# A change to a kernel

A Trainium2 kernel in raw Bass. Each change is traced through the code before it is run; then its result is given, and at the end why.

## The inputs

The reference program's inputs, by name, type and shape:

~~~text
x: float32 [4, 512, 128]
ctx_1024: float32 [4, 77, 128]
L0_xattn_Wq: float32 [128, 128]
L0_xattn_bq: float32 [128]
L0_xattn_Wk: float32 [128, 128]
L0_xattn_bk: float32 [128]
L0_xattn_Wv: float32 [128, 128]
L0_xattn_bv: float32 [128]
L0_xattn_Wo: float32 [128, 128]
L0_xattn_bo: float32 [128]
L0_ffn_w_router: float32 [8, 128]
L0_ffn_Wg: float32 [8, 256, 128]
L0_ffn_Wu: float32 [8, 256, 128]
L0_ffn_Wd: float32 [8, 128, 256]
L0_ffn_sg: float32 [256, 128]
L0_ffn_su: float32 [256, 128]
L0_ffn_sd: float32 [128, 256]
L1_attn_W_qkv: float32 [384, 128]
L1_xattn_ln_media_w: float32 [128]
L1_xattn_ln_media_b: float32 [128]
L1_xattn_ln_lat_w: float32 [128]
L1_xattn_ln_lat_b: float32 [128]
L1_xattn_Wq: float32 [128, 1024]
L1_xattn_bq: float32 [1024]
L1_xattn_Wkv: float32 [128, 2048]
L1_xattn_bkv: float32 [2048]
L1_xattn_Wout: float32 [1024, 128]
L1_xattn_bout: float32 [128]
L1_ffn_cn_w1: float32 [128, 128]
L1_ffn_cn_b1: float32 [128]
L1_ffn_cn_w2: float32 [128, 64]
L1_ffn_cn_b2: float32 [64]
L1_ffn_cn_w3: float32 [64, 32]
L1_ffn_cn_b3: float32 [32]
L1_ffn_cn_w4: float32 [32, 1]
L1_ffn_cn_b4: float32 [1]
L1_ffn_gc_w1: float32 [128, 64]
L1_ffn_gc_b1: float32 [64]
L1_ffn_gc_w2: float32 [64, 32]
L1_ffn_gc_b2: float32 [32]
L1_ffn_gc_w3: float32 [32, 1]
L1_ffn_gc_b3: float32 [1]
L1_ffn_adaptive_range: float32 [1]
~~~

## The kernel

This version passes the check below. Parts that the changes do not touch are left out, as marked.

~~~python
from contextlib import ExitStack
import concourse.bass as bass
from concourse import mybir
F32 = mybir.dt.float32
F32R = mybir.dt.float32r
U32 = mybir.dt.uint32
ACT = mybir.ActivationFunctionType
ALU = mybir.AluOpType
AX = mybir.AxisListType
P = 128
B, S, D = 4, 512, 128
NT = S // P
TILES = B * NT
CK = 77
NH = 16
DH = D // NH
# ... lines 17 to 22 stand in the diff
KB = (KEYS + P - 1) // P
E, HID = 8, 256
EXPERTS = E + 1
HB = HID // P
CYCLES = 3
CHUNKS = (NH * CK + P - 1) // P
HG = 4
HPG = NH // HG
# ... lines 31 to 89 left out
        for kind, b in between0(tt):
# ... lines 91 to 106 left out
def lane_v_tasks():
# ... lines 108 to 111 left out
        for kind, b in between0(tt):
# ... lines 113 to 120 left out
    t += [("kv", 0), ("kv", 1)] + [("oD", 0, h) for h in range(2)]
# ... lines 122 to 125 left out
            t += [("twist", c, b)]
    t += [("back", b) for b in range(B - 2, B)]
    return {key: n for n, key in enumerate(t)}
# ... lines 129 to 134 stand in the diff
NORM_STEPS = {(p, slot): (i, b) for p, b in LAT_STEPS.items() for i, slot in enumerate((1, 3, 4, 6))}
def step_tasks(p):
    t = {}
    if p + 2 < PAIRS:
        t[0], t[3], t[5] = [("Q", p + 2)], [("K", p + 2)], [("Kt", p + 2)]
# ... lines 140 to 157 stand in the diff
    if p in LAT_STEPS:
        t.setdefault(9, []).append(("latT", LAT_STEPS[p]))
    return t
def splits(tasks, slot):
    now = [(key, 0) for key in tasks.get(slot, []) if key[0] in ("Q", "K", "Kt")]
    return ([(key, 1) for key in tasks.get(slot - 1, []) if key[0] in ("Q", "K")] + now
            + [(key, 1) for key, _ in now if key[0] == "Kt"])
# ... lines 165 to 171 stand in the diff
        for slot in range(SLOTS):
            t += step_tasks(p).get(slot, [])
    return {key: n for n, key in enumerate(t + EPILOGUE)}
PJ = proj_tasks()
def decoder(nc, x, ctx, wq0, bq0, wk0, bk0, wv0, bv0, wo0, bo0, w_router, w_g, w_u, w_d, s_g, s_u, s_d, w_qkv,
# ... lines 177 to 179 left out
    with es:
        def sb(name, shape, dt=F32):
            return es.enter_context(nc.sbuf_tensor(name, shape, dt))
        def sem(name):
            return es.enter_context(nc.semaphore(name))
# ... lines 185 to 192 left out
        BIG = sb("BIG", [P, 6656])
# ... lines 194 to 203 left out
        ident = sb("ident", [P, P])
# ... lines 205 to 251 left out
        KVB = sb("KVB", [P, B, D + NH])
        qa_at = (nc.sbuf_base + 31) // 32 * 32
        QA = [[sb(f"QA{r}{h}", [P, S], F32R) for h in range(2)] for r in range(3)]
        KA = [[sb(f"KA{r}{h}", [P, KEYS_PAD], F32R) for h in range(2)] for r in range(3)]
        QB = [[sb(f"QB{r}{h}", [P, S], F32R) for h in range(2)] for r in range(3)]
        KBt = [[sb(f"KB{r}{h}", [P, KEYS_PAD], F32R) for h in range(2)] for r in range(3)]
        mxm = sb("mxm", [P, 2, 2, NT])
# ... lines 259 to 269 stand in the diff
            return nc.alloc_sbuf_tensor_at(name, shape, F32R, offset=at)
        UPHI = over("UPHI", reg_at, [P, 2, EXPERTS * HB, P])
        UPLO = over("UPLO", vxa_at, [P, 2, EXPERTS * HB, P])
        XHI = over("XHI", reg_at + 4 * (6400 - 2 * S), [P, 2, S])
        XLO = over("XLO", xt_at, [P, B, S])
        WQHI, WQLO = over("WQHI", big_at + 4 * 5184, [P, INNER]), over("WQLO", wq1_at, [P, INNER])
        MEDHI, MEDLO = over("MEDHI", big_at + 4 * 6208, [P, B, KEYS_PAD - S]), over("MEDLO", medt_at, [P, B, KEYS_PAD - S])
        WKVHI, WKVLO = over("WKVHI", big_at + 4 * 3072, [P, 2 * INNER]), over("WKVLO", reg_at + 4 * (6400 - 2 * INNER), [P, 2 * INNER])
        LATHI, LATLO = over("LATHI", x_odd_at, [P, B, S]), over("LATLO", xt_at, [P, B, S])
        DG = Y[:].rearrange("p b t d -> p b (t d)")
        RBv = BIG[:, 0:2048].rearrange("p (b n) -> p b n", b=B)
        EX = BIG[:, 2048:6144].rearrange("p (r t n) -> p r t n", r=2, t=NT)
        GX = REG[:, 0:1024].rearrange("p (r n) -> p r n", r=2)
        SM = BIG[:, 0:2 * NH * CK].rearrange("p (r n) -> p r n", r=2)
# ... lines 284 to 286 left out
        ctxn = vflat[0:CK, 3 * NW + 2048 + 2 * B * CK:3 * NW + 2048 + 2 * B * CK + B * D].rearrange("p (b d) -> p b d", b=B)
        KBD = nc.alloc_sbuf_tensor_at("KBD", [P, B, HPG, CK], F32, offset=qa_at)
        VBD = nc.alloc_sbuf_tensor_at("VBD", [P, CHUNKS, B, 3 * (DH + 1)], F32, offset=qa_at + 4 * B * HPG * CK)
        bv1b = BIG[:, 5120:5120 + NHP * P].rearrange("p (c n) -> p c n", c=NHP)
        C0, C0T = Y, XT
        SG = BIG[:, 0:2048].rearrange("p (r n) -> p r n", r=4)
        HX = BIG[:, 2048:5120].rearrange("p (r k n) -> p r k n", r=3, k=HB)
        QD = X_EVEN[:].rearrange("p (b t) n -> p b t n", b=B)
        KD = Y
        VXv = vflat[:, 3 * NW:3 * NW + B * NT * (D + 1)].rearrange("p (b t n) -> p b t n", b=B, t=NT)
        SQ = vflat[:, 3 * NW + B * NT * (D + 1):3 * NW + B * NT * (D + 1) + 2 * NT * D].rearrange("p (a t n) -> p a t n", a=2, t=NT)
        NSQ = 2 * NT * NH
        sums_at = 3 * NW + B * NT * (D + 1) + 2 * NT * D
        SSQ = [vflat[:, sums_at + NSQ * b:sums_at + NSQ * b + NSQ] for b in range(B - 1)] + [BIG[:, 6520:6520 + NSQ]]
# ... lines 301 to 307 stand in the diff
        H1 = BIG[:, 0:2048].rearrange("p (b n) -> p b n", b=B)
        H2 = BIG[:, 2048:4096].rearrange("p (b n) -> p b n", b=B)
        H3 = BIG[:, 4096:6144].rearrange("p (b n) -> p b n", b=B)
        TH = REG[:, 0:2048].rearrange("p (b n) -> p b n", b=B)
        CP = REG[:, 2048:4096].rearrange("p (b n) -> p b n", b=B)
        PS = es.enter_context(nc.psum_tensor("PS", [P, 8, 512], F32))
        def bank_a(n):
            return PS[:, 4 + n % 2, :]
        def bank_v(n):
            return PS[:, 6 + n % 2, :]
        x_in = [sem(f"x_in{b}") for b in range(B)]
        ctx_in, w0_in, moe_in, qkv_in, perc_in, cn_in, wkv_in = (sem(n) for n in ("ctx_in", "w0_in", "moe_in", "qkv_in", "perc_in", "cn_in", "wkv_in"))
        consts = sem("consts")
        a_full, a_free, v_full, v_free = (sem(n) for n in ("a_full", "a_free", "v_full", "v_free"))
        var_ready, rstd_ready, x_ready = sem("var_ready"), sem("rstd_ready"), sem("x_ready")
        dve_seq, act_seq = sem("dve_seq"), sem("act_seq")
        sq_ready, ss_ready, rn_ready, diag_ready = (sem(n) for n in ("sq_ready", "ss_ready", "rn_ready", "diag_ready"))
        dots_ready, sim_ready, exp_ready = sem("dots_ready"), sem("sim_ready"), sem("exp_ready")
        xr_ready = sem("xr_ready")
        wide_hi, wide_lo, lathi_ready, latlo_ready, med_ready = (sem(n) for n in ("wide_hi", "wide_lo", "lathi_ready", "latlo_ready", "med_ready"))
        uphi_ready, uplo_ready, xhi_ready, xlo_ready = (sem(n) for n in ("uphi_ready", "uplo_ready", "xhi_ready", "xlo_ready"))
        vbd_in, bv1_ready, setup_done = (sem(n) for n in ("vbd_in", "bv1_ready", "setup_done"))
        s0_ready, s0_sub, p0_ready = (sem(n) for n in ("s0_ready", "s0_sub", "p0_ready"))
        dl_ready, etop_ready = sem("dl_ready"), sem("etop_ready")
        g_ready, u_ready, silu_ready, h_ready = (sem(n) for n in ("g_ready", "u_ready", "silu_ready", "h_ready"))
        vx_ones, sqq_ready, ssq_ready, lnorm_ready, pow_ready, qkn_ready, spe_ready, sp_ready, kvb_ready = (
            sem(n) for n in ("vx_ones", "sqq_ready", "ssq_ready", "lnorm_ready", "pow_ready", "qkn_ready", "spe_ready", "sp_ready", "kvb_ready"))
        pj_full, pj_free, hi_ready, twin_ready = (sem(n) for n in ("pj_full", "pj_free", "hi_ready", "twin_ready"))
# ... lines 336 to 341 stand in the diff
        WIDE = ([(wq1s[:, 512 * n:512 * n + 512], WQHI[:, 512 * n:512 * n + 512], WQLO[:, 512 * n:512 * n + 512]) for n in range(2)]
                + [(MEDT[:], MEDHI[:], MEDLO[:])]
# ... lines 344 to 353 stand in the diff
                sp.dma_start(XS["0"][:, NT * b:NT * b + NT, :], x[b].rearrange("(t p) d -> p t d", p=P)).then_inc(x_in[b], 16)
            sp.dma_start(ctx_sb[:], ctx.rearrange("b k d -> k b d")).then_inc(ctx_in, 16)
# ... lines 356 to 372 left out
            sp.dma_start(b1s[:, 1, :], bkv1[:, 0:NHP]).then_inc(perc_in, 16)
            sp.dma_start(b1s[:, 2, :], bkv1[:, NHP:2 * NHP]).then_inc(perc_in, 16)
# ... lines 375 to 387 left out
            sp.wait_ge(v_free, LV["v0",] + 1)
# ... lines 389 to 393 left out
            for p in range(PAIRS):
                r = p % 3
                sp.wait_ge(pj_free, PJ["c", p] + 1)
# ... lines 397 to 405 left out
        def _(pool):
            pool.memset(ident[:], 0.0).then_inc(consts, 1)
# ... lines 408 to 421 left out
            pool.affine_select(out=hmask[:], in_=hmask[:], compare_op=ALU.is_ge, fill=0.0, base=0,
                               pattern=[[-DH, NH]], channel_multiplier=1).then_inc(consts, 1)
            pool.wait_ge(consts, 15)
            pool.affine_select(out=hmask[:], in_=hmask[:], compare_op=ALU.is_ge, fill=0.0, base=DH - 1,
                               pattern=[[DH, NH]], channel_multiplier=-1).then_inc(consts, 1)
# ... lines 427 to 431 left out
            def settled(ins):
                setup[0] += 1
                ins.then_inc(setup_done, 1)
                pool.wait_ge(setup_done, setup[0])
# ... lines 436 to 461 left out
            pool.wait_ge(v_free, LV["cb0",] + 1)
            def residual0(b):
                pool.wait_ge(a_full, LA["xT", "B", b] + 1)
                pool.tensor_tensor(xtile("A", b), xtile("A", b), CB0[:].unsqueeze(1).broadcast_to([P, NT, D]), ALU.add).then_inc(xr_ready, 1)
            for b in range(B - 1):
                residual0(b)
            def split_x(b):
                pool.wait_ge(xhi_ready, b + 1)
                pool.wait_ge(v_full, LV["router", b] + 1)
# ... lines 471 to 494 left out
            def invert(b):
                pool.wait_ge(ssq_ready, b + 1)
                pool.tensor_tensor(SSQ[b], SSQ[b], half_neg[:, 0:1].broadcast_to([P, NSQ]), ALU.pow).then_inc(pow_ready, 1)
# ... lines 498 to 509 left out
            rstd(("D", 0))
            rstd(("lat", 0))
            split_lat(0)
# ... lines 513 to 519 stand in the diff
                for h in range(2):
                    own, other = slice(DW * h, DW * h + DW), slice(DW * (1 - h), DW * (1 - h) + DW)
                    pool.wait_ge(hi_ready, 6 * p + {"Q": 0, "K": 2, "Kt": 4}[kind] + h + 1)
                    if kind == "Q":
                        dst, src = QB[r][h][own, :], QA[r][h][own, :]
                    elif kind == "K":
                        dst, src = KA[r][h][other, 0:S], KA[r][h][own, 0:S]
                    else:
                        dst, src = KA[r][h][other, S:KEYS_PAD], KA[r][h][own, S:KEYS_PAD]
                    pool.tensor_copy(dst, src.bitcast(F32)).then_inc(twin_ready, 1)
                    pool.wait_ge(twin_ready, 6 * p + {"Q": 0, "K": 2, "Kt": 4}[kind] + h + 1)
            def residual1(b):
                pool.wait_ge(x_ready, LN["lat", b] + 1)
                pool.tensor_tensor(xtile("D", b), xtile("D", b), CB1[:].unsqueeze(1).broadcast_to([P, NT, D]), ALU.add).then_inc(xr_ready, 1)
                pool.wait_ge(xr_ready, B + b + 1)
            def rstd_alone(key):
                rstd(key)
                pool.wait_ge(rstd_ready, LN[key] + 1)
# ... lines 538 to 546 stand in the diff
                for slot in range(SLOTS):
                    for key in step_tasks(p).get(slot, []):
                        if key[0] in ("Q", "K", "Kt"):
                            twins(key)
                    if p in LAT_STEPS:
                        if slot == 1:
                            rstd_alone(("D", LAT_STEPS[p]))
                        elif slot == 4:
                            rstd_alone(("lat", LAT_STEPS[p]))
                        elif slot == 8:
# ... lines 557 to 567 left out
        def _(act):
# ... lines 569 to 596 left out
            def exp0(tt):
                act.wait_ge(s0_sub, tt + 1)
                act.activation(SM[:, tt % 2, :], SM[:, tt % 2, :], ACT.Exp, scale=SCALE_N).then_inc(p0_ready, 1)
            def exp_top(b):
                act.wait_ge(dl_ready, b + 1)
                act.activation(etop[:, b, :], dl[:, b, :], ACT.Exp).then_inc(etop_ready, 1)
# ... lines 603 to 615 left out
            for tt in range(TILES):
                if tt >= 2:
                    act.wait_ge(v_full, LV["pv0", tt - 2] + 1)
# ... lines 619 to 663 left out
            for n in range(B * EXPERTS * HB):
# ... lines 665 to 667 left out
                act.activation(SG[:, n % 4, :], PS[:, n % 2, :], ACT.Silu).then_inc(silu_ready, 1)
# ... lines 669 to 678 left out
                if n == HB * EXPERTS + 2:
                    act.wait_ge(v_full, LV["cb1",] + 1)
# ... lines 681 to 688 left out
            def soft_exp(b):
                act.wait_ge(qkn_ready, b + 1)
                act.activation(QD[:, b], QD[:, b], ACT.Exp).then_inc(spe_ready, 1)
                act.activation(KD[:, b], KD[:, b], ACT.Exp).then_inc(spe_ready, 1)
            def soft_ln(b):
                act.wait_ge(spe_ready, 2 * b + 2)
                act.activation(QD[:, b], QD[:, b], ACT.Ln, bias=ones[:, 0:1])
                act.activation(KD[:, b], KD[:, b], ACT.Ln, bias=ones[:, 0:1]).then_inc(sp_ready, 1)
            def latents(b):
# ... lines 698 to 703 stand in the diff
                soft_ln(b)
            last = B - 1
            evac(("qT", 0), QTD[:, 0, :])
            evac(("qT", 1), QTD[:, 1, :])
            act.wait_ge(v_full, LV["down", B - 1, E] + 1)
# ... lines 709 to 714 left out
            act.activation(SSQ[last], SSQ[last], ACT.Ln, scale=LN_SCALE).then_inc(act_seq, 1)
            act.wait_ge(act_seq, 1)
            act.activation(SSQ[last], SSQ[last], ACT.Exp, scale=-0.5, bias=lnb[:]).then_inc(lnorm_ready, 1)
# ... lines 718 to 720 left out
            def hi(key, h):
                kind, p = key
                r, hp = p % 3, p % NHP
                n = PJ[key]
                own = slice(DW * h, DW * h + DW)
                act.wait_ge(pj_full, n + 1)
                if p >= 3 and kind == "Q" and h == 0:
                    act.wait_ge(sw_ready, SLOTS * (p - 2))
                if kind == "Q":
                    dst, width, bias = QA[r][h][own, :], S, b1s[own, 0, hp:hp + 1]
                elif kind == "K":
                    dst, width, bias = KA[r][h][own, 0:S], S, b1s[own, 1, hp:hp + 1]
                else:
                    dst, width, bias = KA[r][h][own, S:KEYS_PAD], KEYS_PAD - S, b1s[own, 1, hp:hp + 1]
                act.activation(dst, PS[own, 6 + n % 2, 0:width], ACT.Identity, bias=bias).then_inc(hi_ready, 1)
# ... lines 736 to 741 stand in the diff
                        hi(key, h)
                elif key[0] == "soft":
# ... lines 744 to 747 left out
                elif key[0] == "qT":
                    evac(key, QTD[:, key[1], :])
            for p in range(STEPS):
                tasks = step_tasks(p)
                for slot in range(SLOTS):
                    g = SLOTS * p + slot
                    j = slot % KB
                    rows = min(P, KEYS - P * j)
                    act.wait_ge(sw_ready, g + 1)
                    if g >= 4:
                        act.wait_ge(pv_ready, g - 3)
# ... lines 759 to 766 stand in the diff
            act.wait_ge(cn_in, N_CN)
            global_layers = ((gact1[:], 64, ACT.Gelu, 1.0 / S, gnb[0:64, 0:1]), (gact2[:], 32, ACT.Gelu, 1.0, gnb[0:32, 1:2]),
# ... lines 769 to 771 left out
            for c, group, layer in [(c, group, layer) for c in range(CYCLES) for group in coupling_groups(c) for layer in range(4)]:
                dst, func, scale, bias = layers[layer]
                for b in group:
# ... lines 775 to 778 left out
                    evac(("cn", c, layer, b), dst[:, b, :], func=func, scale=scale, bias=bias)
                if c == 0 and layer < 3:
                    if layer == 2:
                        act.wait_ge(coef_ready, 1)
                    gdst, rows, func, scale, bias = global_layers[layer]
                    evac(("gn", layer), gdst, rows=rows, cols=B, func=func, scale=scale, bias=bias)
        @block.vector
        def _(dve):
            count = [0]
            def link(ins):
                count[0] += 1
                ins.then_inc(dve_seq, 1)
                dve.wait_ge(dve_seq, count[0])
# ... lines 792 to 815 left out
            for b in range(B):
                dve.wait_ge(rn_ready, b + 1)
                dve.tensor_tensor(DG[:, b, :].rearrange("p (t n) -> p t n", t=NT), ident[:].unsqueeze(1).broadcast_to([P, NT, P]),
                                  rn[:, NT * b:NT * b + NT].unsqueeze(2).broadcast_to([P, NT, P]), ALU.mult).then_inc(diag_ready, 1)
            def sims(b):
                for j in range(NT):
# ... lines 822 to 826 left out
                    if b >= 2:
                        dve.wait_ge(v_full, LV["oA", b - 2] + 1)
                    dve.tensor_tensor(EX[:, b % 2, j, :], PS[:, j, :], GX[:, n % 2, :], ALU.mult).then_inc(sim_ready, 1)
            def out_a(b):
# ... lines 831 to 834 left out
                dve.wait_ge(v_full, n + 1)
# ... lines 836 to 842 left out
            def context0():
                n = LV["k0",]
                dve.wait_ge(v_full, n + 1)
# ... lines 846 to 851 left out
                dve.wait_ge(v_full, n + 1)
                dve.tensor_copy(v0x[:, :, :, 0:DH], bank_v(n)[0:CK, :].rearrange("p (b h d) -> p b h d", b=B, h=NH)).then_inc(v_free, 1)
                n = LV["cb0",]
                dve.wait_ge(v_full, n + 1)
# ... lines 856 to 868 left out
            def max_sub(tt):
# ... lines 870 to 876 left out
                dve.tensor_tensor(SM[:, r, :].rearrange("p (a h k) -> p a h k", a=HG, h=HPG), scores,
                                  top0.unsqueeze(3).broadcast_to([P, HG, HPG, CK]), ALU.subtract).then_inc(s0_sub, 1)
            def y_b(b):
                n = LV["yB", b]
                dve.wait_ge(v_full, n + 1)
# ... lines 882 to 885 left out
            def divide0(tt):
                b, t = divmod(tt, NT)
                n = LV["pv0", tt]
                dve.wait_ge(v_full, n + 1)
                o = bank_v(n)[:, 0:NH * (DH + 1)].rearrange("p (h d) -> p h d", h=NH)
                link(dve.reciprocal(r0[:, tt % 2, :], o[:, :, DH]))
                dve.tensor_tensor(C0[:, b, t, :].rearrange("p (h d) -> p h d", h=NH), o[:, :, 0:DH],
                                  r0[:, tt % 2, :].unsqueeze(2).broadcast_to([P, NH, DH]), ALU.mult).then_inc(v_free, 1)
            def route(b):
                n = LV["router", b]
                dve.wait_ge(v_full, n + 1)
# ... lines 897 to 926 left out
                    norm_apply(("B", tt // NT - 1), Y[:, tt // NT - 1], xtile("B", tt // NT - 1))
# ... lines 928 to 936 left out
            def gate(n):
# ... lines 938 to 940 left out
                if e_all >= 3:
                    dve.wait_ge(v_full, LV["down", (e_all - 3) // EXPERTS, (e_all - 3) % EXPERTS] + 1)
                dve.tensor_tensor(HX[:, e_all % 3, k, :], PS[:, 2 + n % 2, :], SG[:, n % 4, :], ALU.mult).then_inc(h_ready, 1)
# ... lines 944 to 956 left out
            def accumulate(e_all):
                b, e = divmod(e_all, EXPERTS)
                n = LV["down", b, e]
                dve.wait_ge(v_full, n + 1)
# ... lines 961 to 977 left out
            for e_all in range(B * EXPERTS):
# ... lines 979 to 986 left out
                if e_all == 0:
                    norm_apply(("B", B - 1), Y[:, B - 1], xtile("B", B - 1))
                    combine(B - 2)
                    dve.wait_ge(perc_in, N_PERC)
                    dve.tensor_copy(bv1b, b1s[:, 2, :].unsqueeze(2).broadcast_to([P, NHP, P])).then_inc(bv1_ready, 1)
# ... lines 992 to 994 left out
                if e_all == BIAS_ROW:
                    n = LV["cb1",]
                    dve.wait_ge(v_full, n + 1)
                    dve.tensor_tensor(CB1[:], bank_v(n)[:, 0:D], bout1s[:], ALU.add).then_inc(v_free, 1)
            def gather_kv(b, kv, freed, n):
                dve.tensor_tensor(KVB[:, b, 0:D].rearrange("p (h d) -> p h d", h=NH), kv[:, 0:D].rearrange("p (h d) -> p h d", h=NH),
                                  hmask_s[:].unsqueeze(2).broadcast_to([P, NH, DH]), ALU.mult)
                dve.tensor_scalar_add(kse[:, b:b + 1], kv[:, D:D + 1], KSUM_EPS).then_inc(freed, 1)
                dve.wait_ge(freed, n + 1)
                dve.tensor_scalar_mul(KVB[:, b, D:D + NH], hmask[:], kse[:, b:b + 1]).then_inc(kvb_ready, 1)
# ... lines 1005 to 1030 left out
            for b in range(2):
                n = LV["kv", b]
                dve.wait_ge(v_full, n + 1)
                gather_kv(b, bank_v(n), v_free, n)
            for h in range(2):
                n = LV["oD", 0, h]
                dve.wait_ge(v_full, n + 1)
# ... lines 1038 to 1045 left out
            def lo(key, h):
                kind, p = key
                r, hp = p % 3, p % NHP
                n = PJ[key]
                dve.wait_ge(hi_ready, 6 * p + {"Q": 0, "K": 2, "Kt": 4}[kind] + h + 1)
                rows, other = slice(DW * h, DW * h + DW), slice(DW * (1 - h), DW * (1 - h) + DW)
                if kind == "Q":
                    lead, dst, width, bias = QA[r][h][rows, :], QA[r][h][other, :], S, b1s[rows, 0, hp:hp + 1]
                elif kind == "K":
                    lead, dst, width, bias = KA[r][h][rows, 0:S], KBt[r][h][rows, 0:S], S, b1s[rows, 1, hp:hp + 1]
                else:
                    width = KEYS_PAD - S
                    lead, dst, bias = KA[r][h][rows, S:KEYS_PAD], KBt[r][h][rows, S:KEYS_PAD], b1s[rows, 1, hp:hp + 1]
                ins = dve.scalar_tensor_tensor(dst, PS[rows, 6 + n % 2, 0:width], bias, lead.bitcast(F32), ALU.add, ALU.subtract)
                if h == 1:
                    ins.then_inc(pj_free, 1)
            def value(key):
                _, b, u = key
# ... lines 1064 to 1074 stand in the diff
                dve.wait_ge(pj_full, n + 1)
                if p >= 2:
                    dve.wait_ge(c_in[(p - 2) % 3], 32 * ((p - 2) // 3 + 1))
                dve.tensor_scalar_mul(crow[:, p % 2, :], PS[0:2 * NT, 6 + n % 2, 0:P], -1.0).then_inc(pj_free, 1)
            def task(key):
                kind = key[0]
                n = PJ[key]
                if kind == "V":
                    value(key)
                elif kind == "c":
                    c_rows(key)
                elif kind == "kv":
                    dve.wait_ge(pj_full, n + 1)
                    gather_kv(key[1], PS[:, 6 + n % 2, :], pj_free, n)
                elif kind == "oD":
                    _, b, h = key
                    dve.wait_ge(pj_full, n + 1)
                    quotient_d(b, h, PS[:, 6 + n % 2, :]).then_inc(pj_free, 1)
                    dve.wait_ge(pj_free, n + 1)
# ... lines 1094 to 1102 stand in the diff
                    dve.wait_ge(xr_ready, B + b + 1)
                    dve.tensor_tensor(Y[:, b], PS[:, 6 + n % 2, :].rearrange("p (t d) -> p t d", t=NT), xtile("D", b), ALU.add).then_inc(pj_free, 1)
            def maxima(p, u):
                h, m = divmod(u, 5)
                g = 10 * p + u
                dve.wait_ge(mu_full, g + 1)
                if m < NT:
                    dve.tensor_reduce(mxm[:, p % 2, h, m:m + 1], PS[:, 2 + g % 2, :], AX.X, ALU.max).then_inc(mu_free, 1)
                else:
                    dve.tensor_reduce(mxt[:, p % 2, h, :], PS[:, 2 + g % 2, 0:NT * (KEYS_PAD - S)].rearrange("p (t k) -> p t k", t=NT),
                                      AX.X, ALU.max).then_inc(mu_free, 1)
                    dve.wait_ge(mu_free, g + 1)
# ... lines 1115 to 1128 stand in the diff
                elif key[0] in ("Q", "K", "Kt"):
                    for h in range(2):
                        lo(key, h)
                elif key[0] in ("soft", "qT"):
                    continue
                else:
                    task(key)
            for p in range(STEPS):
                tasks = step_tasks(p)
                for slot in range(SLOTS):
# ... lines 1139 to 1148 stand in the diff
                        latent_norm(*NORM_STEPS[p, slot])
                    if p % NHP == 1 and p > 1:
                        b = p // NHP - 1
                        if slot == 7:
                            dve.wait_ge(pj_free, PJ["yE", b] + 1)
                            norm_stats(("E", b), Y[:, b])
                        elif slot == 8:
                            norm_apply(("E", b), Y[:, b], xtile("E", b))
                    for key in tasks.get(slot, []):
# ... lines 1158 to 1169 stand in the diff
            for b in range(B):
                dve.wait_ge(a_free, LA["xT", "F", b] + 1)
                dve.tensor_reduce(gsum[:, b:b + 1], FS[:, b, :], AX.X, ALU.add).then_inc(gs_ready, 1)
            dve.wait_ge(a_free, LA["gn", 2] + 1)
            link(dve.tensor_scalar(cB[:], gth[:], ar1[:], 0.7, ALU.mult, ALU.mult))
            link(dve.tensor_scalar_add(cB[:], cB[:], 0.1))
            def back(b):
                n = LV["back", b]
                dve.wait_ge(v_full, n + 1)
# ... lines 1179 to 1183 left out
            for c in range(CYCLES):
                for b in range(B):
# ... lines 1186 to 1191 left out
                    dve.wait_ge(v_full, n + 1)
                    dve.tensor_tensor(CP[:, b, :], CP[:, b, :], bank_v(n), ALU.mult).then_inc(v_free, 1)
# ... lines 1194 to 1199 left out
        def _(pe):
# ... lines 1201 to 1205 left out
            def lane_v(key, emit):
# ... lines 1207 to 1209 left out
                emit(bank_v(n)).then_inc(v_full, 1)
            def mm(dst, lhsT, rhs, start=True, stop=True, **kw):
                return pe.matmul(dst, lhsT, rhs, start=start, stop=stop, **kw)
# ... lines 1213 to 1228 left out
            def dots(b):
# ... lines 1230 to 1232 left out
                for j in range(NT):
                    if b:
                        pe.wait_ge(sim_ready, NT * (b - 1) + j + 1)
                    mm(PS[:, j, :], XT[:, b, P * j:P * j + P], XT[:, b, :]).then_inc(dots_ready, 1)
# ... lines 1237 to 1245 left out
            def context0():
# ... lines 1247 to 1256 left out
                pe.wait_ge(setup_done, 1)
# ... lines 1258 to 1281 left out
            def scores0(tt):
# ... lines 1283 to 1286 left out
                else:
                    pe.wait_ge(v_free, LV["k0",] + 1)
# ... lines 1289 to 1308 left out
            def c_t(b):
                pe.wait_ge(v_free, LV["pv0", NT * b + NT - 1] + 1)
# ... lines 1311 to 1347 left out
            def up(e_all):
# ... lines 1349 to 1354 left out
                for k in range(HB):
# ... lines 1356 to 1358 left out
                    product(PS[:, n % 2, :], UPHI[:, 0, HB * e + k, :], UPLO[:, 0, HB * e + k, :], *parts).then_inc(g_ready, 1)
                    if n >= 2:
                        pe.wait_ge(h_ready, n - 1)
                    product(PS[:, 2 + n % 2, :], UPHI[:, 1, HB * e + k, :], UPLO[:, 1, HB * e + k, :], *parts).then_inc(u_ready, 1)
# ... lines 1363 to 1430 left out
            pe.wait_ge(v_free, LV["oD", 0, 1] + 1)
            pe.wait_ge(silu_ready, B * EXPERTS * HB)
            pe.wait_ge(wide_lo, 5)
            def s_wide(p, slot):
# ... lines 1435 to 1437 left out
                if g == 0:
                    pe.wait_ge(setup_done, N_E_OPERANDS)
# ... lines 1440 to 1444 left out
                dst = PS[0:rows, g % 2, :]
                mm(dst, KA[r][h][:, P * j:P * j + rows], QA[r][h][:], stop=False)
                mm(dst, KBt[r][h][:, P * j:P * j + rows], QB[r][h][:], start=False).then_inc(sw_ready, 1)
            def pv(g):
                p, slot = divmod(g, SLOTS)
                h, j = divmod(slot, KB)
                b, hp = divmod(p, NHP)
                head = 2 * p + h
                rows = min(P, KEYS - P * j)
# ... lines 1454 to 1467 stand in the diff
                if u == 0:
                    pe.wait_ge(twin_ready, 6 * (p + 1))
                    pe.wait_ge(pj_free, PJ["Kt", p] + 1)
                if g >= 2:
                    pe.wait_ge(mu_free, g - 1)
                if m < NT:
                    mm(PS[:, 2 + g % 2, :], QA[r][h][:, P * m:P * m + P], KA[r][h][:, 0:S]).then_inc(mu_full, 1)
                else:
                    w = KEYS_PAD - S
                    for t in range(NT):
                        ins = mm(PS[:, 2 + g % 2, w * t:w * t + w], QA[r][h][:, P * t:P * t + P], KA[r][h][:, S:KEYS_PAD])
                    ins.then_inc(mu_full, 1)
            def task(key):
                n = PJ[key]
                if n >= 2:
                    pe.wait_ge(pj_free, n - 1)
                bank = PS[:, 6 + n % 2, :]
                kind = key[0]
                if kind in ("Q", "K", "Kt"):
                    b, hp = divmod(key[1], NHP)
# ... lines 1488 to 1495 left out
                elif kind == "V":
# ... lines 1497 to 1499 left out
                    j, half = divmod(u, 2)
# ... lines 1501 to 1504 left out
                elif kind == "kv":
                    ins = sum_kv(key[1], bank)
                elif kind == "oD":
# ... lines 1508 to 1511 left out
                elif kind == "latT":
                    b = key[1]
                    pe.wait_ge(x_ready, LN["lat", b] + 1)
                    for t in range(NT):
                        ins = pe.transpose(bank[:, P * t:P * t + P], LAT[:, b, t, :], ident[:])
                elif kind == "c":
# ... lines 1518 to 1531 stand in the diff
                ins.then_inc(pj_full, 1)
            for key in PROLOGUE:
                if key[0] == "max":
                    max_unit(0, key[1])
                elif key[0] == "soft":
                    continue
                elif key[0] == "qT":
                    turn_q(key[1])
                else:
                    task(key)
            for p in range(STEPS):
                tasks = step_tasks(p)
                for slot in range(SLOTS):
                    s_wide(p, slot)
                    if p + 1 < PAIRS:
                        for u in MAX_UNITS.get(slot, []):
                            max_unit(p + 1, u)
                    if SLOTS * p + slot:
                        pv(SLOTS * p + slot - 1)
# ... lines 1551 to 1564 stand in the diff
            def back(b):
                pe.wait_ge(state_ready, B * (CYCLES - 1) + b + 1)
                lane_v(("back", b), transposes([FS[:, b, P * t:P * t + P] for t in range(NT)]))
            layers = ((cn1, FS), (cn2, H1), (cn3, H2), (cn4, H3))
            for c, group, layer in [(c, group, layer) for c in range(CYCLES) for group in coupling_groups(c) for layer in range(4)]:
                w, src = layers[layer]
                if c == 0 and layer == 3:
                    pe.wait_ge(pj_free, len(PJ))
                for b in group:
# ... lines 1574 to 1576 left out
                    elif c == 0 and layer == 0:
# ... lines 1578 to 1603 left out
def kernel(**inputs):
# ... lines 1605 to 1620 left out
    for name in _INS:
# ... lines 1622 to 1624 left out
        args.append(nc.dram_tensor(f"in_{name}", a.shape, mybir.dt.from_np(a.dtype), kind="ExternalInput").ap())
    args.append(nc.dram_tensor("out", (B, S, D), F32, kind="ExternalOutput").ap())
# ... lines 1627 to 1629 left out
~~~

## The check

Each version is built for the chip and then run in the instruction-level simulator with its race detector on. The run must end, and the outputs must be finite and agree with the reference within bounds. A version can fail by a data race, a semaphore race, a deadlock, NaN or inf, wrong values, a read of memory that it has not written, or a refusal by the build. The simulator fills memory that was never written with NaN and refuses most reads of bytes that still belong to an earlier tile.

## Change 1, to the kernel above

~~~diff
--- before.py
+++ after.py
@@ -17,6 +17,7 @@
 DW = 64
 INNER = NH * DW
 NHP = NH // 2
+HALF = NHP // 2
 PAIRS = B * NHP
 KEYS = S + CK
 KEYS_PAD = KEYS + 1
@@ -129,6 +130,8 @@
 LA, LV = lane_a_tasks(), lane_v_tasks()
 SLOTS = 2 * KB
 STEPS = PAIRS
+HEAD_SLOTS = {2: 1, 7: 0}
+YE_SLOT = 4
 MAX_UNITS = {0: [0], 1: [1, 2], 2: [3, 4], 3: [5, 6], 4: [7], 5: [8, 9]}
 OD_STEPS = {(0, 8): (1, 0), (0, 9): (1, 1), (2, 9): (2, 0), (3, 9): (2, 1), (5, 9): (3, 0), (6, 9): (3, 1)}
 LAT_STEPS = {1: 1, 4: 2, 7: 3}
@@ -140,18 +143,13 @@
     if p + 1 < PAIRS:
         t[6] = [("c", p + 1)]
     b, hp = divmod(p, NHP)
-    if b + 1 < B and hp >= NHP - KB:
-        j = hp - (NHP - KB)
-        t[2] = [("V", b + 1, 2 * j)]
-        t[7] = [("V", b + 1, 2 * j + 1)]
-    if b == 0 and hp < NHP - KB:
-        for slot, j in ((2, 2 * hp), (7, 2 * hp + 1)):
+    half, step = divmod(hp, HALF)
+    if b + half < B:
+        for slot, j in ((2, 2 * step), (7, 2 * step + 1)):
             if j < KB:
-                t[slot] = [("V", 0, 2 * j + 1)]
-    if p:
-        t[8] = [("oT", p - 1)]
+                t[slot] = [("V", b + half, 2 * j + 1 - half)]
     if b and hp == 0:
-        t[9] = [("yE", b - 1)]
+        t[YE_SLOT] = [("yE", b - 1)]
     for slot in range(8, SLOTS):
         if (p, slot) in OD_STEPS:
             t.setdefault(slot, []).append(("oD",) + OD_STEPS[p, slot])
@@ -165,7 +163,7 @@
 PROLOGUE = ([("Q", 0), ("K", 0), ("Kt", 0), ("soft",), ("V", 0, 0), ("max", 0), ("max", 1), ("V", 0, 2), ("max", 2), ("max", 3),
              ("V", 0, 4), ("max", 4), ("max", 5), ("V", 0, 6), ("max", 6), ("max", 7), ("V", 0, 8), ("max", 8), ("max", 9),
              ("qT", 2), ("c", 0), ("kv", 2), ("Q", 1), ("qT", 3), ("K", 1), ("kv", 3), ("Kt", 1)])
-EPILOGUE = [("oT", PAIRS - 1), ("yE", B - 1)]
+EPILOGUE = [("yE", B - 1)]
 def proj_tasks():
     t = [key for key in PROLOGUE if key[0] not in ("max", "soft", "qT")]
     for p in range(STEPS):
@@ -259,11 +257,11 @@
         mxt = sb("mxt", [P, 2, 2, NT])
         cmx = sb("cmx", [P, 2, 2, NT])
         crow = sb("crow", [2 * NT, 2, P])
-        rden = sb("rden", [P, 2, NT])
         vxa_at = nc.sbuf_base
-        VXA = sb("VXA", [P, 2, KB, NH, DW + 1])
+        VXA = sb("VXA", [P, 2 * KB * NH * (DW + 1)])
+        VX = VXA[:, 0:KB * NHP * 3 * DW].rearrange("p (j c n d) -> p j c n d", j=KB, c=NHP, n=3)
         NW = HB * EXPERTS * D
-        vflat = VXA[:].rearrange("p a j h d -> p (a j h d)")
+        vflat = VXA[:, :]
         up_weights = vflat[:, 0:2 * NW].rearrange("p (a k d) -> p a k d", a=2, d=P)
         wgT, wuT, wdT = (vflat[:, NW * n:NW * n + NW].rearrange("p (k d) -> p k d", d=P) for n in range(3))
         def over(name, at, shape):
@@ -301,7 +299,7 @@
         QTD = XT
         LAT, LATT = Y, XT
         PX = BIG[:, 0:2048].rearrange("p (r n) -> p r n", r=4)
-        CT = BIG[:, 2048:2048 + 2 * NT * P].rearrange("p (r t n) -> p r t n", r=2, t=NT)
+        RD = BIG[:, 2048:2048 + S]
         OT = REG[:, 0:NHP * S].rearrange("p (c n) -> p c n", c=NHP)
         wkv1s = REG[:, 6400 - 2 * INNER:6400]
         FS = XT
@@ -336,6 +334,7 @@
         mu_full, mu_free, cm_ready = (sem(n) for n in ("mu_full", "mu_free", "cm_ready"))
         c_in = [sem(f"c_in{r}") for r in range(3)]
         sw_ready, pw_ready, pv_ready, on_ready = (sem(n) for n in ("sw_ready", "pw_ready", "pv_ready", "on_ready"))
+        ln_ready, rd_ready = sem("ln_ready"), sem("rd_ready")
         gs_ready, coef_ready, state_ready, out_sem = (sem(n) for n in ("gs_ready", "coef_ready", "state_ready", "out_sem"))
         block = es.enter_context(nc.Block())
         N_W0, N_MOE, N_QKV, N_PERC, N_CN = 16 * 8, 16 * 6, 16 * 2, 16 * 10, 16 * 15
@@ -344,10 +343,12 @@
                 + [(wkv1s[:, 512 * n:512 * n + 512], WKVHI[:, 512 * n:512 * n + 512], WKVLO[:, 512 * n:512 * n + 512]) for n in range(4)])
         N_CONST = 20
         N_VBD = 16 * len(value_pieces())
-        N_POOL = 23
+        N_POOL = 22
         N_E_OPERANDS = 20
         def xtile(k, b):
             return XS[k][:, NT * b:NT * b + NT, :]
+        def value_and_ones(j, hp, h, rows):
+            return VX[0:rows, j, hp, h:h + 2, :].rearrange("p n d -> p (n d)")
         @block.sync
         def _(sp):
             for b in range(B):
@@ -513,7 +514,8 @@
             split_wide(5)
             split_wide(6)
             pool.wait_ge(v_full, LV["down", B - 1, E] + 1)
-            settled(pool.memset(VXA[:, 0, :, :, DW:DW + 1], 1.0))
+            pool.wait_ge(v_full, LV["kv", 1] + 1)
+            settled(pool.memset(VX[:, :, :, 1, :], 1.0))
             def twins(key):
                 kind, p = key
                 r = p % 3
@@ -538,9 +540,6 @@
             for key in PROLOGUE:
                 if key[0] in ("Q", "K", "Kt"):
                     twins(key)
-                elif key == ("kv", B - 1):
-                    pool.wait_ge(pj_full, PJ["kv", B - 1] + 1)
-                    settled(pool.memset(VXA[:, 1, :, :, DW:DW + 1], 1.0))
             pool.wait_ge(v_free, LV["cb1",] + 1)
             residual1(0)
             for p in range(STEPS):
@@ -698,6 +697,7 @@
                 evac(("latT", b), LATT[:, b, :], func=ACT.Identity, scale=lnw[:, 2:3], bias=lnw[:, 3:4])
                 act.wait_ge(a_free, LA["latT", b] + 1)
                 act.activation(LATHI[:, b, :], LATT[:, b, :], ACT.Copy).then_inc(lathi_ready, 1)
+            act.preload_act_table_set("natural_log_exp_and_others")
             for b in range(2):
                 soft_exp(b)
             for b in range(2):
@@ -736,6 +736,15 @@
             def lat_lead(b):
                 act.wait_ge(pj_free, PJ["latT", b] + 1)
                 act.activation(LATHI[:, b, :], LATT[:, b, :], ACT.Copy).then_inc(lathi_ready, 1)
+            def head_sums(head):
+                h = head % 2
+                own, sums = slice(DW * h, DW * h + DW), slice(DW * (1 - h), DW * (1 - h) + DW)
+                act.wait_ge(pv_ready, KB * (head + 1))
+                if head >= 2:
+                    act.wait_ge(on_ready, head - 1)
+                act.activation(RD[own, :], PS[sums, 4 + h, :], ACT.Ln).then_inc(ln_ready, 1)
+                act.wait_ge(ln_ready, head + 1)
+                act.activation(RD[own, :], RD[own, :], ACT.Exp, scale=-1.0).then_inc(rd_ready, 1)
             for key in PROLOGUE:
                 if key[0] in ("Q", "K", "Kt"):
                     for h in range(2):
@@ -759,8 +768,11 @@
                     act.activation(PX[0:rows, g % 4, :], PS[0:rows, g % 2, :], ACT.Exp, scale=SCALE_W).then_inc(pw_ready, 1)
                     for key, h in splits(tasks, slot):
                         hi(key, h)
+                    if slot in HEAD_SLOTS and 2 * p - HEAD_SLOTS[slot] >= 0:
+                        head_sums(2 * p - HEAD_SLOTS[slot])
                     if slot == 1 and p - 1 in LAT_STEPS:
                         lat_lead(LAT_STEPS[p - 1])
+            head_sums(2 * PAIRS - 1)
             act.wait_ge(on_ready, 2 * PAIRS)
             for b in range(B - 1):
                 evac(("xT", "F", b), FS[:, b, :])
@@ -1064,11 +1076,15 @@
                 n = PJ[key]
                 j, half = divmod(u, 2)
                 rows = min(P, KEYS - P * j)
-                if b < 2 and u == 0:
-                    dve.wait_ge(setup_done, N_E_OPERANDS + b)
+                if b == 0 and u == 0:
+                    dve.wait_ge(setup_done, N_E_OPERANDS)
+                if b and u == 0:
+                    dve.wait_ge(pv_ready, SLOTS * (NHP * b - NHP // 2))
+                if b and u == 1:
+                    dve.wait_ge(pv_ready, SLOTS * NHP * b)
                 dve.wait_ge(pj_full, n + 1)
-                dve.tensor_copy(VXA[0:rows, b % 2, j, 8 * half:8 * half + 8, 0:DW],
-                                PS[0:rows, 6 + n % 2, :].rearrange("p (h d) -> p h d", h=8)).then_inc(pj_free, 1)
+                dve.tensor_copy(VX[0:rows, j, HALF * half:HALF * half + HALF, 0:3:2, :],
+                                PS[0:rows, 6 + n % 2, :].rearrange("p (c n d) -> p c n d", c=HALF, n=2)).then_inc(pj_free, 1)
             def c_rows(key):
                 p = key[1]
                 n = PJ[key]
@@ -1094,9 +1110,6 @@
                 elif kind == "latT":
                     dve.wait_ge(pj_full, n + 1)
                     dve.tensor_scalar(LATT[:, key[1], :], PS[:, 6 + n % 2, :], lnw[:, 2:3], lnw[:, 3:4], ALU.mult, ALU.add).then_inc(pj_free, 1)
-                elif kind == "oT":
-                    dve.wait_ge(pj_full, n + 1)
-                    dve.tensor_copy(OT[:, key[1] % NHP, :], PS[:, 6 + n % 2, :]).then_inc(pj_free, 1)
                 else:
                     b = key[1]
                     dve.wait_ge(pj_full, n + 1)
@@ -1115,14 +1128,12 @@
                     dve.tensor_tensor(cmx[:, p % 2, h, :], mxm[:, p % 2, h, :], mxt[:, p % 2, h, :], ALU.max).then_inc(cm_ready, 1)
             def head_out(head):
                 p, h = divmod(head, 2)
-                b = p // NHP
-                o = PS[:, 4 + head % 2, 0:NT * (DW + 1)].rearrange("p (t d) -> p t d", t=NT)
-                dve.wait_ge(pv_ready, KB * (head + 1))
-                link(dve.reciprocal(rden[:, head % 2, :], o[:, :, DW]))
-                if p >= 2:
-                    dve.wait_ge(pj_full, PJ["oT", p - 2] + 1)
-                dve.tensor_tensor(CT[:, p % 2, :, DW * h:DW * h + DW], o[:, :, 0:DW],
-                                  rden[:, head % 2, :].unsqueeze(2).broadcast_to([P, NT, DW]), ALU.mult).then_inc(on_ready, 1)
+                b, hp = divmod(p, NHP)
+                own = slice(DW * h, DW * h + DW)
+                dve.wait_ge(rd_ready, head + 1)
+                if b and hp == 0:
+                    dve.wait_ge(pj_full, PJ["yE", b - 1] + 1)
+                dve.tensor_tensor(OT[own, hp, :], PS[own, 4 + h, :], RD[own, :], ALU.mult).then_inc(on_ready, 1)
             for key in PROLOGUE:
                 if key[0] == "max":
                     maxima(0, key[1])
@@ -1139,10 +1150,8 @@
                     if p + 1 < PAIRS:
                         for u in MAX_UNITS.get(slot, []):
                             maxima(p + 1, u)
-                    if slot == 0 and p:
-                        head_out(2 * p - 1)
-                    if slot == KB:
-                        head_out(2 * p)
+                    if slot - 1 in HEAD_SLOTS and 2 * p - HEAD_SLOTS[slot - 1] >= 0:
+                        head_out(2 * p - HEAD_SLOTS[slot - 1])
                     for key, h in splits(tasks, slot - 1):
                         lo(key, h)
                     if (p, slot) in NORM_STEPS:
@@ -1158,12 +1167,11 @@
                         if key[0] not in ("Q", "K", "Kt"):
                             task(key)
             head_out(2 * PAIRS - 1)
-            task(EPILOGUE[0])
             dve.wait_ge(cn_in, N_CN)
             dve.tensor_scalar_mul(cbias[:, 0:1], cnb[:, 3:4], 0.5)
             dve.tensor_scalar_mul(cA[:], ar1[:], 0.3)
             dve.tensor_scalar_mul(cbias[:, 1:2], gnb[:, 2:3], 0.5).then_inc(coef_ready, 1)
-            task(EPILOGUE[1])
+            task(EPILOGUE[0])
             dve.wait_ge(pj_free, PJ["yE", B - 1] + 1)
             norm_stats(("E", B - 1), Y[:, B - 1])
             norm_apply(("E", B - 1), Y[:, B - 1], xtile("E", B - 1))
@@ -1454,14 +1462,11 @@
                 pe.wait_ge(pw_ready, g + 1)
                 if j == 0 and head >= 2:
                     pe.wait_ge(on_ready, head - 1)
-                if j == 0 and hp == 0 and h == 0:
-                    pe.wait_ge(pj_free, PJ["V", b, 2 * KB - (1 if b else 2)] + 1)
-                if j == 0 and h == 0 and p == NHP // 2:
-                    pe.wait_ge(pj_free, PJ["V", 0, 2 * KB - 1] + 1)
-                for t in range(NT):
-                    ins = mm(PS[:, 4 + head % 2, (DW + 1) * t:(DW + 1) * (t + 1)], PX[0:rows, g % 4, P * t:P * t + P],
-                             VXA[0:rows, b % 2, j, 2 * hp + h, :], start=j == 0 and t == 0, stop=j == KB - 1, skip_group_check=True)
-                ins.then_inc(pv_ready, 1)
+                if j == 0 and h == 0 and hp == 0:
+                    pe.wait_ge(pj_free, PJ["V", b, 2 * KB - 2] + 1)
+                if j == 0 and h == 0 and hp == HALF:
+                    pe.wait_ge(pj_free, PJ["V", b, 2 * KB - 1] + 1)
+                mm(PS[:, 4 + h, :], value_and_ones(j, hp, h, rows), PX[0:rows, g % 4, :], start=j == 0, stop=j == KB - 1).then_inc(pv_ready, 1)
             def max_unit(p, u):
                 h, m = divmod(u, 5)
                 g, r = 10 * p + u, p % 3
@@ -1518,14 +1523,9 @@
                     p = key[1]
                     pe.wait_ge(cm_ready, 2 * (p + 1))
                     ins = pe.transpose(bank[0:2 * NT, 0:P], cmx[:, p % 2].rearrange("p h t -> p (h t)"), ident[:])
-                elif kind == "oT":
-                    p = key[1]
-                    pe.wait_ge(on_ready, 2 * (p + 1))
-                    for t in range(NT):
-                        ins = pe.transpose(bank[:, P * t:P * t + P], CT[:, p % 2, t, :], ident[:])
                 else:
                     b = key[1]
-                    pe.wait_ge(pj_free, PJ["oT", NHP * b + NHP - 1] + 1)
+                    pe.wait_ge(on_ready, 2 * NHP * (b + 1))
                     for t in range(NT):
                         for c in range(NHP):
                             ins = mm(bank[:, P * t:P * t + P], OT[:, c, P * t:P * t + P], wout1s[:, c, :], start=c == 0, stop=c == NHP - 1)
@@ -1551,14 +1551,13 @@
                     for key in tasks.get(slot, []):
                         task(key)
             pv(SLOTS * STEPS - 1)
-            task(EPILOGUE[0])
             def input_f(b):
                 pe.wait_ge(x_ready, LN["E", b] + 1)
                 lane_a(("xT", "F", b), transposes(tiles_of(xtile("E", b))))
             pe.wait_ge(on_ready, 2 * PAIRS)
             for b in range(B - 1):
                 input_f(b)
-            task(EPILOGUE[1])
+            task(EPILOGUE[0])
             pe.wait_ge(cn_in, N_CN)
             pe.wait_ge(setup_done, N_POOL)
             global_layers = ((gn1, gsum, 64), (gn2, gact1, 32), (gn3, gact2, P))
~~~

### Trace

1. The hunks in order.
 - Constants: HALF = 4.
 - HEAD_SLOTS = {2: 1, 7: 0} and YE_SLOT = 4.
 - `step_tasks`: V spread over half-batches, oT removed, yE moved from slot 9 to slot 4.
 - EPILOGUE loses oT.
 - SBUF: `rden` goes; VXA is flat, 2*5*16*65 = 10400 floats; view VX is [P,5,8,3,64].
 - CT becomes RD, BIG[2048:2560].
 - Semaphores ln_ready and rd_ready are added. N_POOL goes 23 to 22. `value_and_ones` is added.
 - Pool: one ones memset with an added wait; the second memset goes.
 - ACT: table preload; `head_sums` at slots 2 and 7 and at the end.
 - DVE: `value` waits and destination; the oT task goes; `head_out` is rewritten and placed at slots 3 and 8.
 - PE: `pv` becomes one matmul into bank 4+h; oT goes; yE waits on on_ready.

2. VX layout. Its size is 5*8*192 = 7680, within 10400. For h=0, `VX[0:rows, j, hp, h:h+2, :]` is values then ones, so PSUM rows 0-63 are values and 64-127 sums. For h=1 it is ones then values, so rows 64-127 are values. `own` and `sums` in `head_sums` match both. The value copy has source (c=4, n=2, d=64) = 512 columns and destination planes 0 and 2 of four pairs. Shapes agree, and the output is 512 fp32, one bank. The layout closes.

3. Does the ones memset hit live data? NW = 2*9*128 = 2304, so VXv starts at 6912 with a stride of 4*129 = 516 per batch. Batches 0 and 1 occupy 6912 to 7944; batches 2 and 3 start at 7944, above 7680. The overlap is only with batches 0 and 1, whose sums are ordered by `pool.wait_ge(v_full, LV["kv", 1] + 1)`. The weights in the same bytes are covered by the wait on the last down. One `settled` call is gone from the loop, matching 23 to 22, and N_E_OPERANDS stays 20 since the first memset remains.

4. V schedule. Steps hp 0..2 give V(b, 1,3), (5,7), (9). Steps hp 4..6 give V(b+1, 0,2), (4,6), (8). Batch 0's even units are in the prologue. At step 4 (b=0) the u=0 write of batch 1 waits pv_ready >= 10*(8-4) = 40, the end of step 3, which is when pairs 0..3 are last read. At step 8 slot 2, u=1 waits for 80, and pv(79) is issued in PE slot 0. The pv readers wait for V(b,8) at hp 0 and V(b,9) at hp 4. These writes are ordered.

5. Banks 4 and 5 and RD. In step p, head 2p-1 finishes at pv(10p-1), PE slot 0. ACT sums it in slot 2, waiting pv_ready >= 10p; DVE multiplies in slot 3 after rd_ready. PE reuses that bank at pv(10p+5), slot 6, with `on_ready >= head - 1` = 2p, so head 2p-1 is done. Head 2p is summed in slot 7 after pv(10p+4) and multiplied in slot 8. pv(10p+10) waits for it.
 RD[own] of head-2 is guarded by on_ready >= head-1. The Ln-to-Exp dependency on ACT has an ln_ready wait. RD reuses former HX bytes; ACT has earlier waited for the last down. H2, on the same bytes later, follows ACT's wait on_ready >= 64. No cycle or overlap appears.

6. Operand legality. ACT reads PSUM partitions 64-127 and writes SBUF 0-63, or the reverse; both start at quadrant boundaries. The Trainium skill does not forbid that. The DVE product has one PSUM and one SBUF input on the same partitions. Sums are positive, at least one key's weight each, so Ln is finite. Exp and Ln share one table set, as "ScalarE: Activation LUTs" states; whether `preload_act_table_set` accepts the name cannot be read from the lines.

7. OT reuse. At p = 8b the first write to OT[:, 0] is head 16b, DVE slot 8, after waiting for pj_full of yE(b-1). PE issues yE in slot 4 after on_ready >= 16b; head 16b-1 comes out at DVE slot 3. That is available, so there is no deadlock, and OT is read before rewriting.

8. The projection banks with yE in slot 4. PE puts task n in bank `6 + n % 2` and waits `pe.wait_ge(pj_free, n - 1)`, which means tasks 0..n-2 are freed only if DVE frees them in PJ order. Does the order still hold?
 PJ order of step 8 up to slot 6 (p+2 = 10 < 32, so Q, K, Kt all exist): Q slot 0, V slot 2, K slot 3, yE slot 4, Kt slot 5, c slot 6. Let K be number k; yE is k+1 and Kt is k+2.
 DVE frees K in `lo(key, 1)`, since only `if h == 1: ins.then_inc(pj_free, 1)`. DVE calls `splits(tasks, slot - 1)`. At DVE slot 4 this is splits(3) = [(K,0)]. At slot 5 it is splits(4), whose part from slot 3 gives (K,1). So `lo(K,1)` runs at slot 5, while `task(("yE", 0))` runs at the end of slot 4.

9. Counts through this stretch. Before slot 4, pj_free = k (Q and V freed by slots 2 and 2). PE issues K when pj_free >= k-1 and yE (k+1) when pj_free >= k; both are met. DVE slot 4: lo(K,0) has no increment; yE reads its bank and raises pj_free to k+1. PE slot 5: Kt, n = k+2, waits pj_free >= k+1, which yE's increment meets. Kt goes to bank 6 + k%2, the bank of K. DVE has not yet run lo(K,1), which reads `PS[rows, 6 + n % 2, 0:width]` on rows 64-127 of that bank.

10. Does another wait order PE's Kt behind lo(K,1)? Between them on DVE slot 5 lie maxima for units 8 and 9. PE's unit 9 waits mu_free >= g-1, which covers up to unit 7, done at DVE slot 4. pv(84) needs pw_ready 85, the exp of ACT slot 4, which comes before hi(K,1) on ACT and says nothing of DVE. The lines PE runs inside Q/K/Kt after the pj_free wait (1488-1495) are left out; the printed guard for that bank is the pj_free count alone. ACT's hi(K,1) read at slot 4 is likewise protected only through lo's wait on hi_ready, so it is exposed too.
 In time, PE reaches Kt after max units 8 and 9 and one pv matmul, while DVE must reduce two units before lo(K,1). The overlap is a real one, and "PSUM — Partial Sum Buffer" warns that TensorE writing and VectorE reading one bank and quadrant together is a collision.

11. Do the old positions keep the order? The other single-shot tasks sit at slots 2, 6, 7, 8 and 9: Q's h=1 is freed before slot 2's task, and Kt's both halves at slot 6 come before c. Slot 9 for yE was after all of them. Only slot 4 falls between K's two halves. The increments stay on one engine in order, so this is not a wait met by unordered engines; it is a count that counts the wrong task.

12. Weighing. Steps 0 to 7 have no yE, so nothing fails there. At step 8 slot 5 PE overwrites K's bank with no order against DVE's lo(K,1), and the same recurs at steps 16 and 24. Wrong K low parts could follow, but the race detector meets the unordered PSUM accesses first. A data race in bank 6 or 7 is the forecast; the remaining doubt is the unseen lines in PE's Kt branch and the preload call.

Verdict before the run: it fails with a data race (chance of passing: 10 in 100).

### Result

The version failed with a data race.

~~~text
PsumBankConflict: PSUM bank conflict (core 0): PE WRITE(PS) and the earlier Activation READ(PS) both use PSUM bank 7, partitions 64-95, and nothing orders them: the earlier instruction is Activation instruction #503 and engine PE is only synchronized with Activation instructions through #502.
Prior Instruction I-2180 : ACT Activation wait:S[pj_full]>=68 out=[dt.float32r@KA11_set+37760:[[590, 64], [1, 512]]] in=[dt.float32@PS_set+265728:[[4096, 64], [1, 512]], dt.float32@b1s_set+1546:[[24, 64], [1, 1]], 1, 0] func=ActivationFunctionType.Identity  update:S[hi_ready]++1
Current Instruction I-9641 :  PE Matmult wait:S[latlo_ready]>=2 out=[dt.float32@PS_set+3584:[[4096, 128], [1, 78]]] in=[dt.float32r@MEDHI_55_set+78:[[312, 128], [1, 78]], dt.float32r@WKVHI_57_set+256:[[2048, 128], [1, 128]]] start_tensor_calc=True stop_tensor_calc=False tile_size=(128, 128) tile_position=(0, 0) 
~~~

## Trying a fix

Steps 8 to 11 found this: Kt of pair 10 overwrites K's bank after yE's `pj_free` increment. The read waiting for `pj_full` 68 is task 67, hence bank 7; `KA11` is hi(K,1), rows 64-127. The 78-column Matmult is Kt. yE must follow Kt's halves, before slot 8 reuses OT.

~~~diff
--- before.py
+++ after.py
@@ -132,5 +132,5 @@
 STEPS = PAIRS
 HEAD_SLOTS = {2: 1, 7: 0}
-YE_SLOT = 4
+YE_SLOT = 6
 MAX_UNITS = {0: [0], 1: [1, 2], 2: [3, 4], 3: [5, 6], 4: [7], 5: [8, 9]}
 OD_STEPS = {(0, 8): (1, 0), (0, 9): (1, 1), (2, 9): (2, 0), (3, 9): (2, 1), (5, 9): (3, 0), (6, 9): (3, 1)}
@@ -150,5 +150,5 @@
                 t[slot] = [("V", b + half, 2 * j + 1 - half)]
     if b and hp == 0:
-        t[YE_SLOT] = [("yE", b - 1)]
+        t.setdefault(YE_SLOT, []).append(("yE", b - 1))
     for slot in range(8, SLOTS):
         if (p, slot) in OD_STEPS:
~~~

With yE after c in slot 6, DVE frees K in slot 5, Kt at the start of slot 6, then c and yE: the PJ order. `setdefault` keeps c in the list. Head 2p-1 leaves in DVE slot 3 and OT is rewritten only in slot 8, so no wait cycle appears. The main risk is a fault after step 8 that this stop hid, in the later V writes or the epilogue. Chance of passing: 85 in 100.

The patched version passed the check.

The pass confirms that yE in slot 6, behind c, restores the count at steps 8, 16 and 24; it was not run on a chip. The patch cures the fault and keeps `YE_SLOT`; yE merely comes two slots later than the change placed it. "OT is rewritten only in slot 8" holds for the first write of a new batch; odd heads also write OT in slot 3. The first writes of a new batch stand behind the wait on `PJ["yE", b - 1]` in `head_out`, and with yE in slot 6 also behind the `pj_full` wait in DVE's own yE task; either wait keeps OT until yE has read it.

## Why change 1 failed

The rule comes from the code: PE's `pe.wait_ge(pj_free, n - 1)` means "tasks 0 to n-2 freed" only if DVE frees them in PJ order. The old kernel kept that order because yE sat in slot 9, after both halves of K and Kt. A chip is exposed too: "PSUM — Partial Sum Buffer" calls TensorE writing while ScalarE reads one bank and quadrant an error with wrong data, and only timing would avoid it.

The trace in hindsight. The forecast was right. Steps 8 and 9 decided it, and step 10 also named the exposed ACT read, which is the access reported. Step 12 put DVE's `lo(K,1)` in front; that access is unordered too, but the message shows ACT's.

Step 10 rested partly on the omitted Kt lines; the message shows a `latlo_ready` wait there, and the detector found that nothing orders the pair. The preload doubt in steps 6 and 12 is settled for the build, since the patched version keeps that call and passes. It also keeps the VX and RD layout.

To carry over. When a task is added, moved or split in a schedule whose banks are freed by one shared counter, list the consumer's increments in order, including tasks whose two halves run in different slots, and check that they match the producer's numbering. Where they differ, some other wait must order the last read of a bank before its next write.
